# A change to a kernel

A Trainium2 kernel in raw Bass. Each change is traced through the code before it is run; then its result is given, and at the end why.

## The inputs

The reference program's inputs, by name, type and shape:

~~~text
x: float32 [2, 1024, 256]
ctx_1024: float32 [2, 77, 256]
mask_BxS2_if1: int32 [2, 77]
L0_attn_qW: float32 [4, 64, 64]
L0_attn_qb: float32 [4, 64]
L0_attn_kW: float32 [4, 64, 64]
L0_attn_kb: float32 [4, 64]
L0_attn_vW: float32 [4, 64, 64]
L0_attn_vb: float32 [4, 64]
L0_attn_oW: float32 [4, 64, 64]
L0_attn_ob: float32 [4, 64]
L0_attn_J: float32 [256]
L0_xattn_W0: float32 [256, 256]
L0_xattn_W1: float32 [256, 256]
L0_ffn_w1: float32 [8, 256, 1024]
L0_ffn_b1: float32 [8, 1024]
L0_ffn_w2: float32 [8, 1024, 256]
L0_ffn_b2: float32 [8, 256]
L1_attn_A_param: float32 [256]
L1_attn_B_vec: float32 [256]
L1_attn_C_vec: float32 [256]
L1_attn_D_vec: float32 [256]
L1_attn_W_proj: float32 [256, 256]
L1_attn_b_proj: float32 [256]
L1_attn_gamma: float32 [256]
L1_attn_beta: float32 [256]
L1_xattn_Wq: float32 [256, 256]
L1_xattn_bq: float32 [256]
L1_xattn_Wk: float32 [256, 256]
L1_xattn_bk: float32 [256]
L1_xattn_Wv: float32 [256, 256]
L1_xattn_bv: float32 [256]
L1_xattn_Wo: float32 [256, 256]
L1_xattn_bo: float32 [256]
L1_ffn_w_gate: float32 [768, 256]
L1_ffn_w_up: float32 [768, 256]
L1_ffn_w_down: float32 [256, 768]
~~~

## The kernel

This version passes the check below. Parts that the changes do not touch are left out, as marked.

~~~python
from contextlib import ExitStack
import concourse.bass as bass
import numpy as np
from concourse import mybir
F32 = mybir.dt.float32
F16 = mybir.dt.float16
I16 = mybir.dt.int16
U16 = mybir.dt.uint16
I32 = mybir.dt.int32
ACT = mybir.ActivationFunctionType
ALU = mybir.AluOpType
AX = mybir.AxisListType
MAXABS = bass.bass_isa.ReduceOp.absmax
P = 128
B, L, D = 2, 1024, 256
T = B * L // P
TB = T // B
KD = D // P
H, DH = 16, 16
NP = H // 2
UN = B * NP
NQ = 4
DQ = D // NQ
LC = 77
E, FF = 8, 1024
FT = FF // P
TE = T // E
I1, IC = 768, 768 // P
HC = H // KD
NC5 = -(-HC * LC // P)
BLK = 32
G4 = T // 4
LN_EPS = 1e-5
QUAT_EPS = 1e-6
QK_UP = 64.0
MAGIC = 12582912.0
QMAX = 32767.0
FMIN = float(np.finfo(np.float32).min)
NEGATIVE = {(1, 0), (2, 0), (3, 0), (2, 1), (3, 2), (1, 3)}
MEM_X, FFN_X, CONV_X, XA_X, QFF_X = range(0, 5 * G4, G4)
CONV_N = (CONV_X, CONV_X + 1, CONV_X + 2, CONV_X + 4)
XA_N = (CONV_X + 3, XA_X + 1, XA_X + 2, XA_X + 3)
# ... lines 43 to 48 stand in the diff
REST = H4 * LC - 2 * P
CHUNK = (0, P, 2 * P, 2 * P + 2 * REST, 3 * P + 2 * REST)
ROWS = (P, P, 2 * REST, P, P)
PAIRED = (0, 3, 1, 4, 2)
# ... lines 53 to 58 stand in the diff
SI_DVE = (0, 2, 4)
G2_AT = 17
X_TOP_AT = 3
UI_FIRST = (slice(0, 512), slice(512, T * P))
FINAL = ((0, 4), (4, 4), (8, 4), (12, 2), (14, 2))
def decoder(nc, a, out):
    w_kept = nc.dram_tensor("w_kept", (P, 18, D), F32, kind="Internal").ap()
    with ExitStack() as ctx:
        sems = {}
        def sem(name):
            if name not in sems:
                sems[name] = ctx.enter_context(nc.semaphore(name))
            return sems[name]
        WORDS = 53200
        arena = ctx.enter_context(nc.sbuf_tensor("arena", [P, WORDS], F32))
        PS = ctx.enter_context(nc.psum_tensor("banks", [P, 8, 512], F32))
        class Bump:
            def __init__(self, at, end):
                self.at, self.end = at, end
            def __call__(self, *shape, dt=F32):
                n = int(np.prod(shape))
                words = n if dt in (F32, I32) else (n + 1) // 2
# ... lines 81 to 91 left out
        X = keep(T, D)
        ident = keep(P)
# ... lines 94 to 105 left out
        xmax = keep(T)
# ... lines 107 to 115 left out
        Wq4 = low(KD, 4, D)
        bq4 = low(4, D)
        wraw = low(4, NQ, DQ)
        braw = low(4, NQ, DQ)
# ... lines 120 to 146 left out
        for _ in range(4):
# ... lines 148 to 151 left out
        QKH = att(2, UN, TB, 2, 2 * DH, dt=F16)
        VV = att(UN, TB, 2 * DH)
        QS = [att(TB, 2, 4, DH, dt=F16) for _ in range(2)]
        KS = [att(TB, 2, 4, DH, dt=F16) for _ in range(2)]
        QT = [att(L, dt=F16) for _ in range(2)]
        KT = [att(L, dt=F16) for _ in range(2)]
        PT = [att(2, 2, 512) for _ in range(2)]
        VS = [att(TB, 2, 32) for _ in range(2)]
        xTs = [att(KD, P) for _ in range(2)]
# ... lines 161 to 163 left out
        qk_sb = [prj(2, NQ, DQ) for _ in range(3)]
        sq = [prj(2 * D) for _ in range(2)]
        qn = [prj(2, NQ, DQ) for _ in range(2)]
        n2 = [prj(2, DQ) for _ in range(2)]
        nrm = [prj(2, DQ) for _ in range(2)]
        a5 = at(16384, 20480)
        ATT = [a5(2, D) for _ in range(2)]
        OT = [a5(2, KD, P) for _ in range(2)]
        rden = [a5(NP, 4) for _ in range(2)]
        mid = at(16384, 24576)
        hT = [mid(FT, TE * P) for _ in range(2)]
        b2b = mid(E, D)
        l1raw = [mid(KD, D) for _ in range(4)]
        XT = at(24576)(KD, T * P)
        zz = at(28672)
        ms = at(12288, 16384)
        memT = [[ms(512) for _ in range(G4)] for _ in range(2)]
        memE = [zz(4, LC) for _ in range(G4)]
        ctxR = zz(B, KD, HC, LC)
        memS = [zz(3, 4) for _ in range(4)]
# ... lines 184 to 202 left out
        qTx = [e0(KD, 512) for _ in range(2)]
# ... lines 204 to 211 left out
        Ex = [e2(HC, LC) for _ in range(3)] + [Ex3]
# ... lines 213 to 215 left out
        UF = f1(IC, T * P)
        GF = f1(IC, T * P)
        f2 = at(24576)
        ui = f2(IC, T * P, dt=I16)
        gi = f2(IC, T * P, dt=I16)
        si = [f2(T * P, dt=U16) for _ in range(2)]
        ones_row = l0x_late(P)
        spent = Bump(5000, 5000 + 2 * KD * I1)(T * P)
        f4 = at(24576 + IC * T * P)
        g_signed = [f4(IC, P, dt=I16) for _ in range(4)]
        u_signed = [f4(IC, P, dt=I16) for _ in range(4)]
# ... lines 227 to 230 left out
        def bank(n, dt=F32):
            v = PS[:, n, :]
            return v if dt == F32 else v.bitcast(dt)
# ... lines 234 to 236 left out
        def _(sp):
# ... lines 238 to 241 left out
            for g in range(G4):
                sp.dma_start(X[:, 4 * g:4 * g + 4, :], xf[:, 4 * g:4 * g + 4, :]).then_inc(sem(f"x_in{g}"), 16)
                if g == 0:
                    for m, b in enumerate(("qb", "kb", "vb", "ob")):
                        sp.dma_start(braw[:, m].rearrange("p w o -> p (w o)"),
                                     row(a["L0_attn_" + b].rearrange("w o -> (w o)")).to_broadcast([P, D])).then_inc(sem("quat_b_in"), 16)
# ... lines 248 to 255 left out
            sp.dma_start(keepm.bitcast(I32), a["mask_BxS2_if1"].rearrange("b l -> (b l)").rearrange("(a n) -> a n", a=1)
                         .to_broadcast([P, B * LC])).then_inc(sem("mem_in"), 16)
# ... lines 258 to 264 left out
            def turned(u):
# ... lines 266 to 268 left out
                if u >= 2:
                    sp.wait_ge(sem("qk_done"), 2 * TB * (u - 1))
                sp.dma_start(QT[u % 2].rearrange("p (k n) -> p k n", k=TB), QS[u % 2].rearrange("p k h s d -> p k (h s d)"),
# ... lines 272 to 275 left out
                sp.dma_start(KT[u % 2].rearrange("p (k n) -> p k n", k=TB), KS[u % 2].rearrange("p k h s d -> p k (h s d)"),
# ... lines 277 to 291 left out
            for i, w in enumerate(("L1_attn_b_proj", "L1_attn_gamma", "L1_attn_beta", "L1_xattn_bo")):
                sp.dma_start(bc1[:, i], row(a[w]).to_broadcast([P, D])).then_inc(sem("l1_w_in"), 16)
            sp.dma_start(bvb, row(a["L1_xattn_bv"]).to_broadcast([P, D])).then_inc(sem("l1_w_in"), 16)
            sp.dma_start(b2b.rearrange("p e d -> p (e d)"), row(a["L0_ffn_b2"].rearrange("e d -> (e d)")).to_broadcast([P, E * D])).then_inc(sem("ffn_b_in"), 16)
# ... lines 296 to 314 left out
        def _(pool):
            pool.memset(ident, 0.0).then_inc(sem("const"), 1)
            pool.memset(ctxv.rearrange("p b d -> p (b d)"), 0.0).then_inc(sem("ctx_zeroed"), 1)
            pool.wait_ge(sem("const"), 1)
            pool.affine_select(out=ident, in_=ident, compare_op=ALU.not_equal, fill=1.0, base=0,
                               pattern=[[-1, P]], channel_multiplier=1).then_inc(sem("const"), 1)
            pool.wait_ge(sem("const"), 2)
            pool.tensor_copy(ident16, ident).then_inc(sem("const"), 1)
            pool.memset(ones, 1.0).then_inc(sem("const"), 1)
            pool.memset(qeps, QUAT_EPS / QK_UP ** 2).then_inc(sem("const"), 1)
            pool.memset(expo, -0.5).then_inc(sem("const"), 1)
            pool.memset(minus_magic, -MAGIC).then_inc(sem("magic"), 1)
            pool.memset(Gm.rearrange("p b l -> p (b l)"), 0.0).then_inc(sem("const"), 1)
            for w in range(2):
                pool.memset(VS[w].rearrange("p t h w -> p (t h w)"), 0.0).then_inc(sem("const"), 1)
            def ln_power(step, n, at=0):
                pool.wait_ge(sem("ln_stat"), step + 1)
                pool.tensor_scalar(veps[:, at:at + n], mv[:, at:at + n, 1], LN_EPS, None, ALU.add).then_inc(sem("ln_eps"), 1)
                pool.wait_ge(sem("ln_eps"), step + 1)
                pool.tensor_tensor(rstd[:, at:at + n], veps[:, at:at + n], expo[:, at:at + n], ALU.pow).then_inc(sem("ln_rstd"), 1)
            def low_part(t):
                pool.wait_ge(sem("qn"), t + 1)
                pool.wait_ge(sem("qk_hi"), t + 1)
                u0 = NP * (t // TB)
                src = qn[t % 2].rearrange("p m c d -> p m (c d)").rearrange("p m (u w) -> p m u w", u=NP)
                for m in range(2):
                    hi, lo = (QKH[:, m, u0:u0 + NP, t % TB, part, :] for part in range(2))
# ... lines 342 to 348 stand in the diff
                pool.wait_ge(sem("n2_half"), t + 1)
                if t >= 2:
                    pool.wait_ge(sem("nrm"), t - 1)
# ... lines 352 to 357 stand in the diff
                                         bq4[:, 3:4, :].to_broadcast([P, 4, D]), ALU.add)
                ins.then_inc(sem("x_plus_bo"), 1)
            for q in range(8):
                ln_power(LN_A + q, 2, 2 * (q % 2))
            for hop in range(2):
                for g in range(G4):
                    pool.memset(memT[hop][g], 0.0).then_inc(sem("memT_zeroed"), 1)
            for g in range(G4):
                ln_power(LN_B + g, 4, 4 * (g % 2))
            pool.memset(hmask, 1.0).then_inc(sem("l1_mask"), 1)
            pool.wait_ge(sem("l1_mask"), 1)
            pool.affine_select(out=hmask, in_=hmask, compare_op=ALU.is_ge, fill=0.0, base=0,
                               pattern=[[-DH, HC]], channel_multiplier=1).then_inc(sem("l1_mask"), 1)
            pool.wait_ge(sem("l1_mask"), 2)
            pool.affine_select(out=hmask, in_=hmask, compare_op=ALU.is_ge, fill=0.0, base=DH - 1,
                               pattern=[[DH, HC]], channel_multiplier=-1).then_inc(sem("l1_mask"), 1)
            pool.memset(vmask, 1.0).then_inc(sem("l1_mask"), 1)
            pool.wait_ge(sem("l1_mask"), 4)
            for n, (i0, i1) in enumerate(((0, 3), (3, NC5))):
                pool.affine_select(out=vmask[:, i0:i1], in_=vmask[:, i0:i1], compare_op=ALU.is_ge, fill=0.0, base=CHUNK[i0],
                                   pattern=[[P, i1 - i0], [-LC, HC]], channel_multiplier=1).then_inc(sem("l1_mask"), 1)
# ... lines 379 to 382 left out
            for e in range(E):
                pool.wait_ge(sem("xg_tr"), FFN_X + e // 2 + 1)
                pool.tensor_tensor(X[:, 2 * e:2 * e + 2, :], X[:, 2 * e:2 * e + 2, :],
                                   b2b[:, e:e + 1, :].to_broadcast([P, 2, D]), ALU.add).then_inc(sem("x_plus_b2"), 1)
            def x_plus_bproj(g):
                pool.wait_ge(sem("ln_c"), 2 * g + 2 if g < 2 else E)
                pool.tensor_tensor(XB3[g], X[:, 4 * g:4 * g + 4, :], bc1[:, 0:1, :].to_broadcast([P, 4, D]), ALU.add).then_inc(sem("x3_plus"), 1)
            def x_plus_beta(g):
                pool.tensor_tensor(XG[g], X[:, 4 * g:4 * g + 4, :], bc1[:, 2:3, :].to_broadcast([P, 4, D]), ALU.add).then_inc(sem("x3_plus"), 1)
# ... lines 392 to 402 left out
            def x_plus_bo(g):
                pool.wait_ge(sem("xg_tr"), XA_N[g] + 1)
                pool.tensor_tensor(X[:, 4 * g:4 * g + 4, :], X[:, 4 * g:4 * g + 4, :],
                                   bc1[:, 3:4, :].to_broadcast([P, 4, D]), ALU.add).then_inc(sem("x_plus_box"), 1)
            def weights(n):
                pool.wait_ge(sem("xa_rs"), n + 1)
                pool.tensor_tensor(Ex[n % 4], Ex[n % 4], rdx[:, n % 4, :, None].to_broadcast([P, HC, LC]), ALU.mult).then_inc(sem("xa_w"), 1)
# ... lines 410 to 435 left out
        def _(act):
            act.dma_start(Jb, row(a["L0_attn_J"]).to_broadcast([P, D])).then_inc(sem("j_in"), 16)
# ... lines 438 to 442 left out
            for c in (1, 3):
                for o in range(NQ):
                    ins = act.activation(Wq4[64:128, c // 2, :, DQ * o:DQ * o + DQ], wraw[64:128, :, c ^ o, :], ACT.Copy, scale=sgn(c, o))
            ins.then_inc(sem("quat_w_upper"), 1)
            def x_evac(t):
                act.wait_ge(sem("x_tr"), t + 1)
                if t >= 2:
                    act.wait_ge(sem("v_mm"), t - 1)
                act.activation(xTs[t % 2], bank(t % 2)[:, 0:KD * P].rearrange("p (k n) -> p k n", k=KD), ACT.Copy).then_inc(sem("xT"), 1)
            def v_evac(t):
                act.wait_ge(sem("v_mm"), t + 1)
                act.activation(VV[:, NP * (t // TB):NP * (t // TB) + NP, t % TB, :],
                               bank(3 + 2 * (t % 2))[:, 0:D].rearrange("p (u w) -> p u w", u=NP), ACT.Copy).then_inc(sem("v_evac"), 1)
            def square(t):
                act.wait_ge(sem("qk_biased"), t + 1)
                if t >= 2:
                    act.wait_ge(sem("n2"), t - 1)
                act.activation(sq[t % 2], qk_sb[t % 3].rearrange("p m c d -> p (m c d)"), ACT.Square).then_inc(sem("sq"), 1)
            def norm(t):
                act.wait_ge(sem("n2"), t + 1)
                if t >= 2:
                    act.wait_ge(sem("qn"), t - 1)
                act.activation(nrm[t % 2].rearrange("p m d -> p (m d)"), n2[t % 2].rearrange("p m d -> p (m d)"), ACT.Sqrt,
                               scale=1.0 / QK_UP ** 2, bias=qeps).then_inc(sem("nrm"), 1)
            def high(t):
                act.wait_ge(sem("qn"), t + 1)
                u0 = NP * (t // TB)
                act.activation(QKH[:, :, u0:u0 + NP, t % TB, 0, :],
# ... lines 471 to 485 stand in the diff
                    n = 2 * (TB * u + kt) + half
                    act.wait_ge(sem("qk_done"), n + 1)
                    if half == 0 and TB * u + kt >= 2:
                        act.wait_ge(sem("pv_done"), TB * u + kt - 1)
                    act.activation(PT[kt % 2][:, half], PS[:, 2 * (n % 3):2 * (n % 3) + 2, :], ACT.Exp,
                                   scale=DH ** -0.5 / QK_UP ** 2).then_inc(sem("exp_done"), 1)
            act.activation(jred, jred, ACT.Exp)
            for u in range(UN):
                for kt in range(TB):
                    exps(u, kt)
            for q in range(8):
                act.wait_ge(sem("at_tr"), q + 1)
                if q >= 2:
                    act.wait_ge(sem("wo_mm"), q - 1)
                act.activation(OT[q % 2].rearrange("p h k n -> p (h k n)"), bank(4 + q % 2), ACT.Copy).then_inc(sem("oT"), 1)
            def xT_evac(n, g, b0=0):
                act.wait_ge(sem("xg_tr"), n + 1)
                act.activation(XT[:, :, 512 * g:512 * g + 512], PS[:, b0:b0 + 2, :], ACT.Copy).then_inc(sem("xgT"), 1)
            def l1_weight(n):
                act.wait_ge(sem("l1_wtr"), n + 1)
# ... lines 506 to 638 left out
            for c in range(IC):
                if c == 0:
                    act.wait_ge(sem("f_u_scale"), 1)
                for part in UI_FIRST if c == 0 else (slice(0, T * P),):
                    act.activation(ui[:, c, part], UF[:, c, part], ACT.Abs, scale=sc[:, 26:27]).then_inc(sem("f_ui"), 1)
# ... lines 644 to 656 left out
            for t in range(T):
# ... lines 658 to 660 left out
                if t + 4 < T:
                    f_signed(t + 4)
        @block.vector
        def _(dve):
            chain = [0]
            def link(ins):
                chain[0] += 1
                ins.then_inc(sem("dve_chain"), 1)
                dve.wait_ge(sem("dve_chain"), chain[0])
            dve.wait_ge(sem("j_in"), 16)
            link(dve.tensor_scalar(Jk, Jb, float(1 / (2 * np.pi)), MAGIC, ALU.mult, ALU.add))
            link(dve.tensor_scalar(Jk, Jk, MAGIC, None, ALU.subtract))
            link(dve.scalar_tensor_tensor(Jb, Jk, -6.28125, Jb, ALU.mult, ALU.add))
            link(dve.scalar_tensor_tensor(Jb, Jk, -float(2 * np.pi - 6.28125), Jb, ALU.mult, ALU.add))
            dve.tensor_scalar(Jb, Jb, 3.1415925, -3.1415925, ALU.min, ALU.max).then_inc(sem("j_red"), 1)
            dve.wait_ge(sem("quat_w_in"), 16 * 8)
            for c in (0, 2):
                for o in range(NQ):
                    ins = dve.tensor_scalar(Wq4[0:64, c // 2, :, DQ * o:DQ * o + DQ], wraw[0:64, :, c ^ o, :], sgn(c, o), None, ALU.mult)
            ins.then_inc(sem("quat_w"), 1)
            dve.wait_ge(sem("quat_b_in"), 16 * 4)
            for n, c in enumerate((1, 2, 3)):
                for o in range(NQ):
                    dst = bq4[:, :, DQ * o:DQ * o + DQ]
                    ins = dve.scalar_tensor_tensor(dst, braw[:, :, c ^ o, :], sgn(c, o), dst if n else braw[:, :, o, :], ALU.mult, ALU.add)
# ... lines 686 to 689 left out
            def mask():
                dve.wait_ge(sem("mem_in"), 16 * 5)
                link(dve.tensor_scalar(maskb.rearrange("p b l -> p (b l)"), keepm.bitcast(I32), 0.0, FMIN, ALU.is_equal, ALU.mult))
                dve.tensor_scalar(keepm, maskb.rearrange("p b l -> p (b l)"), 0.0, None, ALU.is_equal).then_inc(sem("mem_mask"), 1)
            def biased(t):
                dve.wait_ge(sem("qk_mm"), t + 1)
                if t >= 3:
                    dve.wait_ge(sem("sq"), t - 2)
                    dve.wait_ge(sem("qn"), t - 2)
                dve.tensor_tensor(qk_sb[t % 3].rearrange("p m c d -> p (m c d)"), bank(2 + 2 * (t % 2)), bq4[:, 0:2].rearrange("p m d -> p (m d)"),
                                  ALU.add).then_inc(sem("qk_biased"), 1)
            def normed(t):
                dve.wait_ge(sem("nrm"), t + 1)
                if t >= 2:
                    dve.wait_ge(sem("qk_lo"), t - 1)
                link(dve.reciprocal(nrm[t % 2], nrm[t % 2]))
                dve.wait_ge(sem("qk_biased"), t + 1)
                dve.tensor_tensor(qn[t % 2], qk_sb[t % 3], nrm[t % 2][:, :, None, :].to_broadcast([P, 2, NQ, DQ]), ALU.mult).then_inc(sem("qn"), 1)
            def low_part(t):
                dve.wait_ge(sem("qn"), t + 1)
                u0 = NP * (t // TB)
                src = qn[t % 2].rearrange("p m c d -> p m (c d)").rearrange("p m (u w) -> p m u w", u=NP)
                hi, lo = (QKH[:, :, u0:u0 + NP, t % TB, part, :] for part in range(2))
                link(dve.tensor_copy(hi, src))
# ... lines 714 to 719 stand in the diff
                    dve.wait_ge(sem("v_evac"), TB)
                    dve.wait_ge(sem("qk_lo"), TB)
                    dve.tensor_scalar(bq4[:, 2], bq4[:, 2], ec, None, ALU.mult)
                    for v in range(2):
                        ins = dve.tensor_scalar(VS[v][:, :, :, DH:DH + 1], ones[:, 0:1, None, None].to_broadcast([P, TB, 2, 1]), ec, None, ALU.mult)
                    link(ins)
                if u >= 2:
                    dve.wait_ge(sem("q_turned"), 16 * (u - 1))
                for s in range(4):
                    ins = dve.tensor_copy(QS[w][:, :, :, s, :], QKH[:, 0, u, :, s // 2, :].rearrange("p t (h d) -> p t h d", h=2))
                ins.then_inc(sem("qs"), 1)
                if u >= 2:
                    dve.wait_ge(sem("k_turned"), 16 * (u - 1))
                for s in range(4):
                    ins = dve.tensor_copy(KS[w][:, :, :, s, :], QKH[:, 1, u, :, s % 2, :].rearrange("p t (h d) -> p t h d", h=2))
                ins.then_inc(sem("ks"), 1)
                if u >= 2:
                    dve.wait_ge(sem("pv_done"), TB * (u - 1))
                for h in range(2):
                    bias = bq4[:, 2, 2 * DH * (u % NP) + DH * h:2 * DH * (u % NP) + DH * h + DH]
                    ins = dve.scalar_tensor_tensor(VS[w][:, :, h, 0:DH], VV[:, u, :, DH * h:DH * h + DH], ec,
                                                   bias[:, None, :].to_broadcast([P, TB, DH]), ALU.mult, ALU.add)
                ins.then_inc(sem("vs"), 1)
            def quantised(n, part):
                s6 = slice(6 * n, 6 * n + 6)
                w = wq[:, s6].rearrange("p k (j i) -> p (k j) i", i=BLK)
                wi = wint[:, s6].rearrange("p k (j i) -> p (k j) i", i=BLK)
                s, r = (v[:, s6].rearrange("p k j -> p (k j)") for v in (wsc, wrc))
                if part == 0:
                    dve.wait_ge(sem(("w_gate_raw", "w_up_raw", "w_down_raw")[n]), 16)
                    link(dve.tensor_reduce(s, w, AX.X, ALU.max, apply_absolute_value=True))
                    link(dve.tensor_scalar(s, s, float(np.float32(1) / np.float32(7)), 1e-12, ALU.mult, ALU.max))
                elif part == 1:
                    link(dve.reciprocal(r, s))
# ... lines 754 to 768 stand in the diff
                    dve.wait_ge(sem("mem_ctx_tr"), 1)
                    dve.tensor_copy(ctxT, bank(6)[:, 0:KD * B * LC].rearrange("p (k l) -> p k l", k=KD)).then_inc(sem("mem_ctxT"), 1)
                    dve.wait_ge(sem("vec_tr"), 1)
                    dve.tensor_copy(vecT, bank(7)[:, 0:E * FT + 6 * KD]).then_inc(sem("vec_T"), 1)
                if t == 6:
                    dve.wait_ge(sem("mem_mask"), 1)
                    for k in range(KD):
                        dve.wait_ge(sem("mem_cw_mm"), k + 1)
                        dve.tensor_tensor(CWT[:, k], bank(6 + k)[:, 0:2 * B * LC].rearrange("p (i l) -> p i l", i=2),
                                          keepm[:, None, :].to_broadcast([P, 2, B * LC]), ALU.mult).then_inc(sem("mem_cw"), 1)
# ... lines 779 to 792 stand in the diff
                view, n = tiles
                for j in range(n):
                    ins = dve.bn_stats(bstat[:, at + j, :], view(j))
                link(ins)
                for j in range(n):
                    ins = dve.bn_aggr(mv[:, at + j, :], bstat[:, at + j, :])
                return ins
            def normalise(src, dst, n, at=0):
                for j in range(n):
                    ins = dve.tensor_scalar(dst(j), src(j), mv[:, at + j, 0:1], rstd[:, at + j:at + j + 1], ALU.subtract, ALU.mult)
                return ins
            def pair(q):
                t = TB * (q // 4) + q % 4
                return lambda j: X[:, t + 4 * j, :]
            for q in range(8 + 3):
                if q < 8:
                    dve.wait_ge(sem("o_tr"), q + 1)
                    if q >= 2:
                        dve.wait_ge(sem("at_tr"), q - 1)
                    o = PS[:, 2 * (q % 2):2 * (q % 2) + 2, :].rearrange("p a b -> p (a b)").rearrange("p (u j w) -> p u j w", u=NP, j=4)
                    link(dve.reciprocal(rden[q % 2], o[:, :, :, DH]))
                    for half in range(2):
                        ins = dve.tensor_tensor(ATT[q % 2][:, half].rearrange("p (u h d) -> p u h d", u=NP, h=2),
                                                o[:, :, half::2, 0:DH], rden[q % 2][:, :, half::2, None].to_broadcast([P, NP, 2, DH]), ALU.mult)
                    ins.then_inc(sem("att"), 1)
                if 2 <= q < 8 + 2:
                    r = q - 2
                    t = TB * (r // 4) + r % 4
# ... lines 821 to 823 left out
                    link(dve.tensor_tensor(xv, bank(6 + r % 2).rearrange("p (h d) -> p h d", h=2), xv, ALU.add))
# ... lines 825 to 829 left out
            def mem_scores(hop, g):
# ... lines 831 to 834 left out
                link(dve.tensor_tensor(e, bank(2 + g).rearrange("p (j l) -> p j l", j=4)[:, :, 0:LC],
                                       maskb[:, g // 2:g // 2 + 1, :].to_broadcast([P, 4, LC]), ALU.add))
                link(dve.tensor_reduce(m[:, 0], e, AX.X, ALU.max))
                dve.tensor_tensor(e, e, m[:, 0, :, None].to_broadcast([P, 4, LC]), ALU.subtract).then_inc(sem("mem_d"), 1)
            def mem_weights(hop, g):
                dve.wait_ge(sem("mem_e"), G4 * hop + g + 1)
                e, m = memE[g], memS[g]
                link(dve.tensor_reduce(m[:, 1], e, AX.X, ALU.add))
                link(dve.reciprocal(m[:, 2], m[:, 1]))
                dve.tensor_tensor(e, e, m[:, 2, :, None].to_broadcast([P, 4, LC]), ALU.mult).then_inc(sem("mem_w"), 1)
            def mem_residual(g):
# ... lines 846 to 848 left out
                dve.scalar_tensor_tensor(xv.rearrange("p t d -> p (t d)"), xv.rearrange("p t d -> p (t d)"), 2.0,
                                         PS[:, b0:b0 + 2, :].rearrange("p a b -> p (a b)"), ALU.mult, ALU.add).then_inc(sem("mem_y"), 1)
# ... lines 851 to 862 left out
            for b in range(B):
                dve.tensor_copy(ctxR[:, b], ctxT[:, :, None, LC * b:LC * b + LC].to_broadcast([P, KD, HC, LC])).then_inc(sem("ctx_rep"), 1)
# ... lines 865 to 870 left out
            for c in range(KD):
                dve.wait_ge(sem("l1_k_mm"), 1)
                link(dve.tensor_scalar(kTx, bank(6)[:, D * c:D * c + B * LC], bkT[:, c:c + 1], -DH ** -0.5, ALU.add, ALU.mult))
# ... lines 874 to 877 left out
            for n, i in enumerate((4, 0, 1, 2, 3)):
                rows = ROWS[i]
                dve.wait_ge(sem("l1_v_mm"), n + 1)
                for b in range(B):
                    link(dve.tensor_tensor(vtmp.rearrange("p k d -> p (k d)")[0:rows, 0:D], bank(V_BANK[i])[0:rows, D * b:D * b + D], bvb[0:rows], ALU.add))
                    for k in range(KD):
                        ins = dve.tensor_tensor(Vx[0:rows, b, k, i].rearrange("p (h d) -> p h d", h=HC),
                                                vtmp.rearrange("p k d -> p (k d)")[0:rows, P * k:P * k + P].rearrange("p (h d) -> p h d", h=HC),
                                                vmask[0:rows, i, :, None].to_broadcast([rows, HC, DH]), ALU.mult)
# ... lines 887 to 889 left out
            for k in range(KD):
                dve.memset(Apow[:, k, 0:1], 1.0)
                ins = dve.tensor_tensor_scan(Apow[:, k, 1:L], sc[:, 20 + k:21 + k].to_broadcast([P, L - 1]),
                                             ones.to_broadcast([P, L - 1]), 1.0, ALU.mult, ALU.mult)
# ... lines 894 to 897 left out
            def convolved(n, part):
# ... lines 899 to 901 left out
                if part == 0:
# ... lines 903 to 906 left out
                    link(dve.tensor_tensor_scan(r, ones.to_broadcast([P, L]), z, 0.0, ALU.mult, ALU.add))
                else:
                    link(dve.tensor_tensor(z, r, CBrev[:, k, :], ALU.mult))
                    dve.scalar_tensor_tensor(r, xt, convD[:, k:k + 1], z, ALU.mult, ALU.add).then_inc(sem("conv"), 1)
            dve.sem_inc(sem("ffn_y_free"), 2)
            def expert_stats(e, at=0):
# ... lines 913 to 915 left out
                dve.tensor_tensor(xv, bank(4 + e % 2).rearrange("p (t d) -> p t d", t=2), xv, ALU.add).then_inc(sem("ffn_y_free"), 1)
# ... lines 917 to 932 left out
            def conv_out(g):
# ... lines 934 to 937 left out
                dve.tensor_tensor(xb.rearrange("p t d -> p (t d)"), PS[:, b0:b0 + 2, :].rearrange("p a b -> p (a b)"),
                                  xb.rearrange("p t d -> p (t d)"), ALU.add).then_inc(sem("proj_y"), 1)
# ... lines 940 to 942 left out
            def conv_affine(g, part):
                if part == 0:
# ... lines 945 to 947 left out
                for j in range(4):
                    xb = XB3[g][:, j, :]
                    if part == 0:
                        ins = dve.scalar_tensor_tensor(xb, xb, mv[:, j, 0:1], bc1[:, 1, :], ALU.subtract, ALU.mult)
                    else:
                        ins = dve.scalar_tensor_tensor(X[:, 4 * g + j, :], xb, rstd[:, j:j + 1], XG[g][:, j, :], ALU.mult, ALU.add)
# ... lines 954 to 976 left out
            def denom(n):
                dve.wait_ge(sem("xa_e"), n + 1)
                sums = mxs[:, 32 + 8 * (n % 4):40 + 8 * (n % 4)]
                link(dve.tensor_reduce(sums, Ex[n % 4], AX.X, ALU.add))
                dve.reciprocal(rdx[:, n % 4, :], sums).then_inc(sem("xa_rs"), 1)
            def residual(g, half):
# ... lines 983 to 986 left out
                dve.tensor_tensor(xv, bank(6 + half), xv, ALU.add).then_inc(sem("xa_y"), 1)
# ... lines 988 to 1031 left out
            def scale(src, dst, factor):
                link(dve.tensor_scalar(sc[:, dst:dst + 1], sc[:, src:src + 1], factor, None, ALU.mult))
                link(dve.tensor_scalar(sc[:, dst:dst + 1], sc[:, dst:dst + 1], float(np.float32(1) / np.float32(QMAX)), 1e-12, ALU.mult, ALU.max))
                link(dve.reciprocal(sc[:, dst + 2:dst + 3], sc[:, dst:dst + 1]))
            def magnitude(dst, src):
                return dve.tensor_reduce(dst, src, AX.X, ALU.max, apply_absolute_value=True)
# ... lines 1038 to 1044 left out
            for g in range(G4):
                dve.wait_ge(sem("xgT"), QFF_X + g + 1)
                for k in ((slice(0, 1), slice(1, 2)) if g == 0 else (slice(0, KD),)):
                    xt = XT[:, k, 512 * g:512 * g + 512]
                    link(dve.tensor_scalar(xt, xt, sc[:, 22:23], MAGIC, ALU.mult, ALU.add))
                    dve.tensor_scalar(xt, xt, MAGIC, None, ALU.subtract).then_inc(sem("xq"), 1)
# ... lines 1051 to 1098 left out
            for c in range(IC):
                for n, part in enumerate(UI_FIRST if c == 0 else (slice(0, T * P),)):
                    q = c + 1 if c else n
                    dve.wait_ge(sem("f_ui"), q + 1)
                    ins = dve.tensor_tensor_reduce(spent[:, part], gi[:, c, part], ui[:, c, part], 1.0, 0.0, ALU.mult, ALU.max, accum_out=xmax[:, 8 + q:9 + q])
# ... lines 1104 to 1115 left out
            def f_round(t):
                o = UF[:, :, P * t:P * t + P]
                dve.wait_ge(sem("f_o"), t + 1)
                dve.tensor_scalar(o, o, sc[:, 34:35], MAGIC, ALU.mult, ALU.add).then_inc(sem("f_round"), 1)
                if t + 2 < T:
# ... lines 1121 to 1123 left out
            for i, (t, n) in enumerate(FINAL):
# ... lines 1125 to 1127 left out
                dve.scalar_tensor_tensor(xv, PS[:, t % 8 // 2:(t % 8 + n) // 2, :].rearrange("p a b -> p (a b)"), sc[:, 33:34], xv,
                                         ALU.mult, ALU.add).then_inc(sem("down_y"), 1)
                dve.wait_ge(sem("down_y"), i + 1)
                stats((view, n)).then_inc(sem("ln_stat"), 1)
                for q in range(t + 8, min(t + 12, T)):
# ... lines 1133 to 1136 left out
        def _(pe):
            pe.wait_ge(sem("const"), 9)
            def x_turn(t):
                pe.wait_ge(sem(f"x_in{t // 4}"), 16)
                if t >= 2:
                    pe.wait_ge(sem("xT"), t - 1)
                for k in range(KD):
                    mm = pe.transpose(bank(t % 2)[:, P * k:P * k + P], X[:, t, P * k:P * k + P], ident)
                mm.then_inc(sem("x_tr"), 1)
            def project(t):
                pe.wait_ge(sem("xT"), t + 1)
                if t >= 2:
                    pe.wait_ge(sem("qk_biased"), t - 1)
                    pe.wait_ge(sem("v_evac"), t - 1)
                pb = 2 + 2 * (t % 2)
                for k in range(KD):
                    mm = pe.matmul(bank(pb), xTs[t % 2][:, k], Wq4[:, k, 0:2, :].rearrange("p m d -> p (m d)"), start=(k == 0), stop=(k == KD - 1))
                mm.then_inc(sem("qk_mm"), 1)
                for k in range(KD):
                    mm = pe.matmul(bank(pb + 1)[:, 0:D], xTs[t % 2][:, k], Wq4[:, k, 2, :], start=(k == 0), stop=(k == KD - 1))
                mm.then_inc(sem("v_mm"), 1)
            def scores(n):
                u, kt, half = n // (2 * TB), n // 2 % TB, n % 2
                if n % (2 * TB) == 0:
                    pe.wait_ge(sem("q_turned"), 16 * u + 16)
                    pe.wait_ge(sem("k_turned"), 16 * u + 16)
                if n >= 3:
                    pe.wait_ge(sem("exp_done"), n - 2)
                for h in range(2):
                    mm = pe.matmul(bank(2 * (n % 3) + h), KT[u % 2][64 * h:64 * h + 64, P * kt:P * kt + P],
                                   QT[u % 2][64 * h:64 * h + 64, 512 * half:512 * half + 512], start=True, stop=True)
                mm.then_inc(sem("qk_done"), 1)
            def values(u, kt):
                w = u % 2
                pe.wait_ge(sem("exp_done"), 2 * (TB * u + kt) + 2)
                if kt == 0:
                    pe.wait_ge(sem("vs"), u + 1)
                    if u >= 1:
                        pe.wait_ge(sem("o_evac"), u)
                for h in range(2):
                    for half in range(2):
                        j = 2 * h + half
# ... lines 1179 to 1195 stand in the diff
                    pe.wait_ge(sem("mem_in"), 16 * 5)
                    for k in range(KD):
                        for b in range(B):
                            mm = pe.transpose(bank(6)[:, B * LC * k + LC * b:B * LC * k + LC * b + LC], ctxv[0:LC, b, P * k:P * k + P], ident[0:LC, 0:LC])
                    mm.then_inc(sem("mem_ctx_tr"), 1)
                    pe.wait_ge(sem("vec_in"), 16 * 7)
                    nv = E * FT + 6 * KD
                    pe.transpose(bank(7)[:, 0:nv], vraw[0:nv, :], ident[0:nv, 0:nv]).then_inc(sem("vec_tr"), 1)
                if t == 5:
                    pe.wait_ge(sem("mem_ctxT"), 1)
                    pe.wait_ge(sem("vec_T"), 1)
                    for k in range(KD):
                        for hop in range(2):
                            for m in range(KD):
                                mm = pe.matmul(bank(6 + k)[:, B * LC * hop:B * LC * hop + B * LC], Wmem[:, hop, m, P * k:P * k + P], ctxT[:, m, :],
                                               start=(m == 0), stop=(m == KD - 1))
                        mm.then_inc(sem("mem_cw_mm"), 1)
                if t == 7:
                    pe.wait_ge(sem("mem_cw"), KD)
                    for b in range(B):
                        for k in range(KD):
# ... lines 1217 to 1224 stand in the diff
                attn_unit(u)
            def out_turn(q):
                b, i = q // 4, q % 4
                if q == 0:
                    pe.wait_ge(sem("o_evac"), UN)
                if q >= 2:
                    pe.wait_ge(sem("att"), q - 1)
                for n in range(NP):
                    mm = pe.transpose(PS[:, 2 * (q % 2) + n // 4, P * (n % 4):P * (n % 4) + P], OSB[:, NP * b + n, P * i:P * i + P], ident)
                mm.then_inc(sem("o_tr"), 1)
            def att_turn(q):
                pe.wait_ge(sem("att"), q + 1)
                if q >= 2:
                    pe.wait_ge(sem("oT"), q - 1)
                for n in range(4):
                    mm = pe.transpose(bank(4 + q % 2)[:, P * n:P * n + P], ATT[q % 2][:, n // 2, P * (n % 2):P * (n % 2) + P], ident)
                mm.then_inc(sem("at_tr"), 1)
            def out_proj(q):
                pe.wait_ge(sem("oT"), q + 1)
                if q >= 2:
                    pe.wait_ge(sem("ln_stat"), LN_A + q - 1)
                for half in range(2):
                    for k in range(KD):
                        mm = pe.matmul(bank(6 + q % 2)[:, D * half:D * half + D], OT[q % 2][:, half, k], Wq4[:, k, 3, :], start=(k == 0), stop=(k == KD - 1))
# ... lines 1249 to 1257 left out
            def x_group_turn(ready, n, turn, g, b0=0, lag=0):
# ... lines 1259 to 1261 left out
                for k in range(KD):
                    for j in range(4):
                        mm = pe.transpose(bank(b0 + k)[:, P * j:P * j + P], X[:, 4 * g + j, P * k:P * k + P], ident)
                mm.then_inc(sem("xg_tr"), 1)
            def l1_turn(n):
# ... lines 1267 to 1271 left out
                src = l1raw[n] if n < 4 else WoRaw
                for k in range(KD):
                    for m in range(KD):
                        mm = pe.transpose(bank(6 + n % 2)[:, D * k + P * m:D * k + P * m + P], src[:, m, P * k:P * k + P], ident)
# ... lines 1276 to 1291 left out
            def mem_turn(hop, g):
# ... lines 1293 to 1296 left out
                for j in range(4):
                    mm = pe.transpose(bank(g % 2)[0:LC, P * j:P * j + P], memE[g][:, j, :], ident)
# ... lines 1299 to 1410 left out
            def x_turn4(g):
# ... lines 1412 to 1418 left out
                for k in range(KD):
                    for j in range(4):
                        mm = pe.transpose(bank(6 + k)[:, P * j:P * j + P], X[:, 4 * g + j, P * k:P * k + P], ident)
# ... lines 1422 to 1442 left out
            def p_turn(n):
# ... lines 1444 to 1447 left out
                for c, i in enumerate(PAIRED):
                    mm = pe.transpose(PS[0:ROWS[i], 4 + c // 4, P * (c % 4):P * (c % 4) + P], e[:, CHUNK[i]:CHUNK[i] + ROWS[i]], ident)
# ... lines 1450 to 1480 left out
            def wq_turn(n):
# ... lines 1482 to 1487 left out
                for j in range(4):
                    i = 4 * (n % 3) + j
                    if w < 2:
                        k, c = i // IC, i % IC
                        src = wraw1[:, IC * w + c, P * k:P * k + P]
                    else:
                        c, k = i // KD, i % KD
                        src = wraw1[:, 12:18].rearrange("p (k c) d -> p k (c d)", k=KD)[:, k, P * c:P * c + P]
                    mm = pe.transpose(bank(n % 2)[:, P * j:P * j + P], src, ident)
# ... lines 1497 to 1542 left out
            def x_top():
                pe.wait_ge(sem("x_amax"), 1)
                pe.transpose(bank(2)[0:1, 0:P], sc[:, 0:1], ident).then_inc(sem("x_amax_row"), 1)
# ... lines 1546 to 1568 left out
            for t in range(T):
# ... lines 1570 to 1595 left out
~~~

## The check

Each version is built for the chip and then run in the instruction-level simulator with its race detector on. The run must end, and the outputs must be finite and agree with the reference within bounds. A version can fail by a data race, a semaphore race, a deadlock, NaN or inf, wrong values, a read of memory that it has not written, or a refusal by the build. The simulator fills memory that was never written with NaN and refuses most reads of bytes that still belong to an earlier tile.

## Change 1, to the kernel above

~~~diff
--- before.py
+++ after.py
@@ -43,6 +43,8 @@
 LN_A, LN_B, LN_C, LN_E, LN_F = 0, 8, 8 + G4, 8 + 3 * G4 + E, 9 + 4 * G4 + E
 LN_CN = tuple(range(LN_C, LN_C + E - 2)) + (LN_C + E, LN_C + E + 3)
 LN_DN = (LN_CN[6] - 2, LN_CN[6] - 1, LN_CN[7] - 2, LN_CN[7] - 1) + tuple(range(LN_CN[7] + 1, LN_E))
+HT = 10
+LATE = T - HT
 UX = T * KD
 AHEAD = 3
 H4 = HC // 2
@@ -53,6 +55,7 @@
 V_BANK = (4, 5, 6, 7, 7)
 VALUES_IN = {None: (6, slice(0, 512)), 0: (6, slice(0, 256)), 1: (2, slice(256, 512))}
 XA_LN = {5: (LN_DN[4],), 7: (LN_DN[5],), 9: (LN_DN[6],), 12: (LN_DN[7],), 17: (LN_E,), 23: (LN_E + 1,), 30: (LN_E + 2,)}
+RSQRT_SEED = 0x5F3759DF
 MATRICES = (1, 2, 0)
 WQ_AT = {UX - 2: (0, 1), UX - 1: (2,)}
 WQ_LAST = ((4, 5), (6, 7), (8,), ())
@@ -342,7 +345,7 @@
                     ins = pool.tensor_tensor(lo, src[:, m], hi, ALU.subtract)
                 ins.then_inc(sem("qk_lo"), 1)
             pool.wait_ge(sem("quat_b"), 1)
-            for t in range(T):
+            for t in range(HT):
                 pool.wait_ge(sem("sq"), t + 1)
                 s4 = sq[t % 2].rearrange("p (m c d) -> p m c d", m=2, c=NQ)
                 pool.tensor_tensor(s4[:, :, 0:2], s4[:, :, 0:2], s4[:, :, 2:4], ALU.add).then_inc(sem("n2_half"), 1)
@@ -352,6 +355,34 @@
                 pool.tensor_tensor(n2[t % 2], s4[:, :, 0], s4[:, :, 1], ALU.add).then_inc(sem("n2"), 1)
                 if t >= 3:
                     low_part(t - 3)
+            def late_norm(i):
+                t = HT + i
+                pool.wait_ge(sem("qk_biased"), t + 1)
+                if i == 0:
+                    pool.wait_ge(sem("qn"), HT)
+                qk = qk_sb[t % 3].rearrange("p m c d -> p (m c d)")
+                pool.tensor_tensor(sq[t % 2], qk, qk, ALU.mult).then_inc(sem("sq"), 1)
+                pool.wait_ge(sem("sq"), t + 1)
+                s4 = sq[t % 2].rearrange("p (m c d) -> p m c d", m=2, c=NQ)
+                pool.tensor_tensor(s4[:, :, 0:2], s4[:, :, 0:2], s4[:, :, 2:4], ALU.add).then_inc(sem("n2_half"), 1)
+                pool.wait_ge(sem("n2_half"), t + 1)
+                if i >= 2:
+                    pool.wait_ge(sem("qn"), t - 1)
+                pool.tensor_tensor(n2[t % 2], s4[:, :, 0], s4[:, :, 1], ALU.add).then_inc(sem("n2"), 1)
+            def late_low(i):
+                t = HT + i
+                pool.wait_ge(sem("qn"), t + 1)
+                u0 = NP * (t // TB)
+                src = qn[t % 2].rearrange("p m c d -> p m (c d)").rearrange("p m (u w) -> p m u w", u=NP)
+                for m in range(2):
+                    hi, lo = (QKH[:, m, u0:u0 + NP, t % TB, part, :] for part in range(2))
+                    ins = pool.tensor_tensor(lo, src[:, m], hi, ALU.subtract)
+                ins.then_inc(sem("qk_lo"), 1)
+            for i in range(LATE + 1):
+                if i < LATE:
+                    late_norm(i)
+                if i >= 1:
+                    late_low(i - 1)
             pool.wait_ge(sem("x_tr"), T)
             for g in range(G4):
                 ins = pool.tensor_tensor(X[:, 4 * g:4 * g + 4, :], X[:, 4 * g:4 * g + 4, :],
@@ -471,15 +502,15 @@
                                qn[t % 2].rearrange("p m c d -> p m (c d)").rearrange("p m (u w) -> p m u w", u=NP), ACT.Copy).then_inc(sem("qk_hi"), 1)
             act.wait_ge(sem("const"), 9)
             x_evac(0)
-            for t in range(T + 1):
-                if t + 1 < T:
+            for t in range(HT + 1):
+                if t + 1 < HT:
                     x_evac(t + 1)
-                if 3 <= t < T:
+                if 3 <= t < HT:
                     high(t - 3)
-                if t < T:
+                if t < HT:
                     square(t)
                     v_evac(t)
-                if 1 <= t <= T:
+                if t >= 1:
                     norm(t - 1)
             def exps(u, kt):
                 for half in range(2):
@@ -714,6 +745,9 @@
                 dve.tensor_tensor(lo, src, hi, ALU.subtract).then_inc(sem("qk_lo"), 1)
             def stage(u):
                 w = u % 2
+                if u == NP:
+                    dve.wait_ge(sem("v_evac"), T)
+                    dve.wait_ge(sem("qk_lo"), T)
                 if u == 0:
                     dve.wait_ge(sem("j_exp"), 1)
                     dve.wait_ge(sem("const"), 9)
@@ -754,15 +788,54 @@
                     link(dve.tensor_tensor(wi, w, r[:, :, None].to_broadcast([P, 48, BLK]), ALU.mult))
                 else:
                     dve.tensor_tensor(w, wi, s[:, :, None].to_broadcast([P, 48, BLK]), ALU.mult).then_inc(sem("w_deq"), 1)
+            def late_x(i):
+                t = HT + i
+                dve.wait_ge(sem("x_tr"), t + 1)
+                dve.tensor_copy(xTs[t % 2], bank(7)[:, 256:512].rearrange("p (k n) -> p k n", k=KD)).then_inc(sem("xT"), 1)
+            def late_biased(i):
+                t = HT + i
+                dve.wait_ge(sem("qk_mm"), t + 1)
+                dve.tensor_tensor(qk_sb[t % 3].rearrange("p m c d -> p (m c d)"), bank(7), bq4[:, 0:2].rearrange("p m d -> p (m d)"),
+                                  ALU.add).then_inc(sem("qk_biased"), 1)
+            def late_qn(i):
+                t = HT + i
+                y, v = nrm[t % 2].rearrange("p m d -> p (m d)"), n2[t % 2].rearrange("p m d -> p (m d)")
+                w = sq[t % 2][:, 0:2 * DQ]
+                dve.wait_ge(sem("n2"), t + 1)
+                if i >= 2:
+                    dve.wait_ge(sem("qk_lo"), t - 1)
+                link(dve.tensor_scalar(v, v, 1.0 / QK_UP ** 2, QUAT_EPS / QK_UP ** 2, ALU.mult, ALU.add))
+                link(dve.tensor_scalar(y.bitcast(I32), v.bitcast(I32), -0.5, float(RSQRT_SEED), ALU.mult, ALU.add))
+                for _ in range(3):
+                    link(dve.scalar_tensor_tensor(w, y, -0.5, y, ALU.mult, ALU.mult))
+                    link(dve.tensor_tensor(w, w, v, ALU.mult))
+                    link(dve.scalar_tensor_tensor(y, w, 1.5, y, ALU.add, ALU.mult))
+                link(dve.tensor_tensor(qn[t % 2], qk_sb[t % 3], nrm[t % 2][:, :, None, :].to_broadcast([P, 2, NQ, DQ]), ALU.mult))
+                u0 = NP * (t // TB)
+                dve.tensor_copy(QKH[:, :, u0:u0 + NP, t % TB, 0, :],
+                                qn[t % 2].rearrange("p m c d -> p m (c d)").rearrange("p m (u w) -> p m u w", u=NP)).then_inc(sem("qn"), 1)
+            def late_v(i):
+                t = HT + i
+                dve.wait_ge(sem("v_mm"), t + 1)
+                dve.tensor_copy(VV[:, NP * (t // TB):NP * (t // TB) + NP, t % TB, :],
+                                bank(7)[:, 0:D].rearrange("p (u w) -> p u w", u=NP)).then_inc(sem("v_evac"), 1)
             def attn_unit(u):
                 if u + 1 < UN:
                     stage(u + 1)
                 if 1 <= u <= 9:
                     quantised((u - 1) // 3, (u - 1) % 3)
+                if u < LATE:
+                    late_biased(u)
+                if 1 <= u <= LATE:
+                    late_qn(u - 1)
+                if u < LATE:
+                    late_v(u)
+                if u + 1 < LATE:
+                    late_x(u + 1)
                 dve.wait_ge(sem("pv_done"), TB * u + TB)
                 dve.tensor_copy(OSB[:, u], bank(6)).then_inc(sem("o_evac"), 1)
-            for t in range(T + 3):
-                if t < T:
+            for t in range(HT + 3):
+                if t < HT:
                     biased(t)
                 if t == 4:
                     mask()
@@ -779,14 +852,13 @@
                 if t == 8:
                     dve.wait_ge(sem("mem_g_mm"), 1)
                     dve.tensor_copy(Gm[0:LC], bank(6)[0:LC, 0:B * LC].rearrange("p (b l) -> p b l", b=B)).then_inc(sem("mem_g"), 1)
-                if 2 <= t < T + 2:
+                if 2 <= t < HT + 2:
                     normed(t - 2)
-                if t >= T:
+                if t >= HT:
                     low_part(t - 3)
-                if t == TB + 3:
+                if t == TB + 2:
                     stage(0)
-            dve.wait_ge(sem("v_evac"), T)
-            dve.wait_ge(sem("qk_lo"), T)
+            late_x(0)
             for u in range(UN):
                 attn_unit(u)
             def stats(tiles, at=0):
@@ -1179,17 +1251,49 @@
                         mm = pe.matmul(PS[32 * j:32 * j + 32, 6, :], VS[w][:, kt, h, :], PT[kt % 2][:, half, h, :],
                                        start=(kt == 0), stop=(kt == TB - 1))
                 mm.then_inc(sem("pv_done"), 1)
+            def late_turn(i):
+                t = HT + i
+                if t % 4 == 0 or i == 0:
+                    pe.wait_ge(sem(f"x_in{t // 4}"), 16)
+                if i >= 1:
+                    pe.wait_ge(sem("qk_biased"), t)
+                for k in range(KD):
+                    mm = pe.transpose(bank(7)[:, D + P * k:D + P * k + P], X[:, t, P * k:P * k + P], ident)
+                mm.then_inc(sem("x_tr"), 1)
+            def late_project(i, kt):
+                t = HT + i
+                x = xTs[t % 2]
+                if kt == 0:
+                    pe.wait_ge(sem("xT"), t + 1)
+                    if i >= 1:
+                        pe.wait_ge(sem("v_evac"), t)
+                if kt < 4:
+                    m, k = kt // 2, kt % 2
+                    mm = pe.matmul(bank(7)[:, D * m:D * m + D], x[:, k], Wq4[:, k, m, :], start=(k == 0), stop=(k == KD - 1))
+                    if kt == 3:
+                        mm.then_inc(sem("qk_mm"), 1)
+                if kt in (5, 6):
+                    k = kt - 5
+                    if k == 0:
+                        pe.wait_ge(sem("qk_biased"), t + 1)
+                    mm = pe.matmul(bank(7)[:, 0:D], x[:, k], Wq4[:, k, 2, :], start=(k == 0), stop=(k == KD - 1))
+                    if k == KD - 1:
+                        mm.then_inc(sem("v_mm"), 1)
+                if kt == 6 and i + 1 < LATE:
+                    late_turn(i + 1)
             def attn_unit(u):
                 for kt in range(TB):
                     for n in range(2 * (TB * u + kt) + 3, 2 * (TB * u + kt) + 5):
                         if n < 2 * TB * UN:
                             scores(n)
                     values(u, kt)
+                    if u < LATE:
+                        late_project(u, kt)
             x_turn(0)
             pe.wait_ge(sem("quat_w"), 1)
             pe.wait_ge(sem("quat_w_upper"), 1)
-            for t in range(T):
-                if t + 1 < T:
+            for t in range(HT):
+                if t + 1 < HT:
                     x_turn(t + 1)
                 project(t)
                 if t == 3:
@@ -1217,8 +1321,9 @@
                             mm = pe.matmul(bank(6)[0:LC, LC * b:LC * b + LC], ctxT[:, k, LC * b:LC * b + LC], CWT[:, k, 1, LC * b:LC * b + LC],
                                            start=(k == 0), stop=(k == KD - 1))
                     mm.then_inc(sem("mem_g_mm"), 1)
-            pe.wait_ge(sem("qk_biased"), T)
-            pe.wait_ge(sem("v_evac"), T)
+            late_turn(0)
+            pe.wait_ge(sem("qk_biased"), HT)
+            pe.wait_ge(sem("v_evac"), HT)
             for n in range(3):
                 scores(n)
             for u in range(UN):
~~~

### Trace

1. The hunks, in order.
   - Constants: HT = 10, LATE = 6, RSQRT_SEED.
   - Pool: the norm loop is cut to t < 10. `late_norm` and `late_low` are added (sq, n2, QKH low parts; sems sq, n2_half, n2, qk_lo).
   - ACT: the projection loop is cut to tiles 0..9.
   - DVE `stage`: waits for v_evac and qk_lo at T move to u == NP.
   - DVE: `late_x`, `late_biased`, `late_qn`, `late_v` are added on bank 7, xTs, qk_sb, nrm, n2, sq, qn, QKH and VV. They are called in `attn_unit`.
   - DVE loop is cut to HT + 3 and `stage(0)` moves to t == 10.
   - PE: `late_turn` and `late_project` use bank 7 inside the attention units. The loop is cut to HT, and the closing waits become HT.

2. Loop cuts. With HT = 10, DVE runs `biased` for 0..9, `normed` for 0..9 at t = 2..11, and `low_part` for 7, 8, 9 at t = 10, 11, 12. Pool runs `low_part(t - 3)` for 0..6, and ACT runs `high` for 0..6 and `norm` for 0..9. The counts meet: qn reaches 10 and qk_lo reaches 10. No tile is lost or doubled.

3. Is `stage(0)` at t == TB + 2 = 10 too early? It waits for qk_lo >= 8 and v_evac >= 8. At t = 10, `normed(8)` waits for qk_lo >= 7 (Pool's tiles 0..6), then DVE's `low_part(7)` gives the eighth. Units 0..7 read only tiles 0..7 of QKH and VV, so unit 1's early staging is covered as well. The second batch begins at unit 8, staged in `attn_unit(7)`. By then `late_v(5)` (unit 5) and `late_qn(5)` (unit 6) have been issued, and the moved waits at T gate the rest.

4. Semaphores that change hands.
   - sq passes from ACT to Pool. `late_norm(0)` waits for qn >= 10, which follows every ACT square.
   - xT passes from ACT to DVE. `late_x(0)` waits for x_tr >= 11, posted by PE after `project(9)` waited for xT >= 10.
   - v_evac passes from ACT to DVE. `late_v(0)` needs v_mm >= 11, from PE after its wait for v_evac >= HT.
   - qk_lo passes from DVE to Pool. `late_low(0)` needs qn >= 11, which DVE posts after `low_part(9)`.
   Every handover is ordered, so no increments mix.

5. Can the engines wait in a circle? Unit 0: PE's `late_turn(0)` gives x_tr 11 and `late_x(0)` gives xT 11. PE at kt = 3 gives qk_mm 11, `late_biased(0)` gives qk_biased 11, kt = 6 gives v_mm 11, and `late_turn(1)` gives x_tr 12. DVE then waits for pv_done 8, which PE reaches. Scores 16 at kt = 6 needs q_turned 32, whose source was staged before `late_biased(0)`. Unit 1: Pool's `late_norm(1)` precedes `late_low(0)` and needs qk_biased 12, which DVE gives before `late_qn(0)`. Unit 3: `late_qn(2)` needs qk_lo 11, posted by `late_low(0)` in Pool's trip 1. Last: `late_qn(5)` needs qk_lo 14, from `late_low(3)` in trip 4. No cycle appears.

6. Slot reuse. `late_biased(3)` (t = 13) rewrites qk_sb[1], read by Pool's square of t = 10; DVE's `late_qn(0)` already waited for n2 11. `late_norm(2)` rewrites sq[0], DVE's scratch `w` in `late_qn(0)`; it waits for qk_biased 13, issued behind that chain. n2[0] waits for qn 11. xTs[0] at t = 10 follows `project(8)`, before x_tr 11 in PE's order; the Trainium skill page on TensorE says matmuls complete in program order. Each slot holds.

7. Arithmetic of `late_qn`. v = n2/4096 + eps/4096, positive and at least about 2.4e-10. The int32 view goes through fp32, so the seed loses only low bits. Three Newton steps y(1.5 - 0.5vy²) give the reciprocal root that sqrt and reciprocal gave before. Shapes are [P, 128] for y, v and w. DVE reads one PSUM operand in `late_biased`, and Pool touches only SBUF. Nothing illegal or inaccurate shows. Whether prj buffers share words with OSB or the quantisation buffers stands in left-out lines and is not judged.

8. Bank 7, byte overlap. The qk matmuls write columns 0:512 after xT >= t + 1 and v_evac >= t, so both earlier readers are finished. The start of m = 1 clears bits after group m = 0 has closed. V writes 0:256 after `pe.wait_ge(sem("qk_biased"), t + 1)`. The next transpose writes 256:512 after the same bias evacuation. By bytes, every reuse is guarded.

9. Bank 7, by bank and quadrant. Does any DVE read run beside a PE write in the other half? PE at kt = 6 issues `mm.then_inc(sem("v_mm"), 1)` and then at once `late_turn(i + 1)`. With i = 0 that waits only for `pe.wait_ge(sem("qk_biased"), t)`, with t = 11. Value 11 was already met before the V matmul. It then transposes into `bank(7)[:, D + P * k:D + P * k + P]`, columns 256..511.

10. On the other side `late_v(0)` waits for v_mm >= 11 and reads `bank(7)[:, 0:D]`, columns 0..255, on all partitions. In unit 0 there is no `late_qn` between `late_biased(0)` and `late_v(0)`, so DVE is likely already parked on v_mm. Its read is released just as PE begins the two transposes. v_evac is waited for only later, at kt = 0 of the next unit. Nothing orders the pair. The Trainium skill page on PSUM states that a TensorE write and a VectorE read of one bank and quadrant collide even at disjoint columns. In i = 1..4 the same pair returns, perhaps separated in time by the DVE chain, but never ordered.

11. Neighbouring pairs in bank 7. `late_biased` against V is gated by qk_biased. `late_x` against the next qk is gated by xT. `late_x(0)` has no PE write to bank 7 beside it, since scores use banks 0..5 and values bank 6. Earlier users of bank 7 (vec_T, mem_cw) were waited for by PE at t = 5 and t = 7. The V read is the only exposed one.

12. Weighing. Handover counts, slots, deadlock and arithmetic close. The one open place is DVE's V evacuation beside the following transpose in bank 7, unordered in trips 0..4 and likely simultaneous in unit 0. The bytes are disjoint, so only a bank-level check reports it. The expected failure is a PSUM bank conflict between `late_v(0)` and `late_turn(1)`.

Verdict before the run: it fails with a data race (chance of passing: 25 in 100).

### Result

The version failed with a data race.

~~~text
PsumBankConflict: PSUM bank conflict (core 0): DVE READ(banks) and the earlier PE WRITE(banks) both use PSUM bank 7, partitions 0-31, and nothing orders them: the earlier instruction is PE instruction #149 and engine DVE is only synchronized with PE instructions through #147.
Prior Instruction I-4741 :  PE Matmult out=[dt.float32@banks_set+3968:[[4096, 128], [1, 128]]] in=[dt.float32@arena_set+4096:[[53200, 128], [1, 128]], dt.float32@arena_set+2944:[[53200, 128], [1, 128]]] start_tensor_calc=True stop_tensor_calc=True is_transpose=True tile_size=(128, 128) tile_position=(0, 0)  update:S[x_tr]++1
Current Instruction I-2662 : DVE TensorCopy wait:S[v_mm]>=11 out=[dt.float32@arena_set+39808:[[53200, 128], [256, 8], [1, 32]]] in=[dt.float32@banks_set+3584:[[4096, 128], [1, 256]]]  update:S[v_evac]++1
~~~

## Trying a fix

Steps 9 and 10 found this fault. PE #149 is the second transpose of `late_turn(1)`, at word 3968 in bank 7; DVE's `v_mm` >= 11 read is `late_v(0)`, ordered only after PE #147. The repair makes `late_turn` wait for the V evacuation.

~~~diff
--- before.py
+++ after.py
@@ -1257,5 +1257,5 @@
                     pe.wait_ge(sem(f"x_in{t // 4}"), 16)
                 if i >= 1:
-                    pe.wait_ge(sem("qk_biased"), t)
+                    pe.wait_ge(sem("v_evac"), t)
                 for k in range(KD):
                     mm = pe.transpose(bank(7)[:, D + P * k:D + P * k + P], X[:, t, P * k:P * k + P], ident)
~~~

For tile t, `v_evac` at t means the previous tile's V has left bank 7, so no transpose runs beside that read in any trip. The replaced `qk_biased` wait repeated the one before the V matmul. New risk is a circle: before `late_v(u)` DVE needs only `v_mm`, Pool's `n2` and `qk_lo`, and earlier units' `pv_done` and turns, so none appears. Buffer sharing in left-out lines remains the main doubt. Chance of passing: 85 in 100.

The patched version passed the check.

The run confirms the patch in the simulator; it was not run on a chip. It cures the fault, giving up the overlap of V evacuation with the next transposes. No second fault showed. The same `v_evac` wait at `kt == 0` now repeats it. The forecast's "DVE needs only" is false: `late_biased` waits for `qk_mm` and `quantised` for the weight loads. PE posts that `qk_mm` before `late_turn(u + 1)`; the lines that issue the weight loads are left out, and that no circle follows from them rests on the run having ended.

## Why change 1 failed

The rule is on the Trainium skill's PSUM page: accesses of two engines to one bank and 32-partition quadrant must be ordered, even at disjoint columns. Before the change, `x_turn` wrote banks 0 and 1 and V had banks 3 and 5, so no `x_turn` transpose shared V's bank. A chip would be harmed when the accesses overlap in time: that page gives PSUM_COLLISION and mostly wrong data for readers. That timing was not run.

The trace in hindsight. The verdict was right, and steps 9 and 10 decided it: the already met value 11, then the unordered read and transposes.

The patched version keeps the handovers, slots and seed arithmetic of steps 2 to 7 as the change wrote them, and its pass settles those doubts in the simulator, including the possible word sharing that step 7 left to omitted lines. Real overlap in time, in unit 0 or later, stays a guess.

To carry over. When several short stages are packed into one PSUM bank, pair each engine's accesses, reads and writes alike, with every other engine's accesses to that bank and quadrant, whatever the columns, and check that some chain of waits orders each pair. Here the transposes' wait was made to cover the evacuation of the V matmul issued just before them.
